# A change to a kernel

A Trainium2 kernel in raw Bass. Each change is traced through the code before it is run; then its result is given, and at the end why.

## The inputs

The reference program's inputs, by name, type and shape:

~~~text
x: float32 [16, 128, 256]
ctx_1024: float32 [16, 128, 256]
mask_BxS2_bf0: bool [16, 128]
L0_attn_ln1_g: float32 [256]
L0_attn_ln1_b: float32 [256]
L0_attn_w_qkv: float32 [256, 768]
L0_attn_b_qkv: float32 [768]
L0_attn_w_out: float32 [256, 256]
L0_attn_b_out: float32 [256]
L0_attn_ln2_g: float32 [256]
L0_attn_ln2_b: float32 [256]
L0_attn_w1: float32 [256, 1024]
L0_attn_b1: float32 [1024]
L0_attn_w2: float32 [1024, 256]
L0_attn_b2: float32 [256]
L0_xattn_Wq: float32 [256, 256]
L0_xattn_bq: float32 [256]
L0_xattn_Wk: float32 [256, 256]
L0_xattn_bk: float32 [256]
L0_xattn_Wv: float32 [256, 256]
L0_xattn_bv: float32 [256]
L0_xattn_Wo: float32 [256, 256]
L0_xattn_bo: float32 [256]
L0_ffn_norm1_w: float32 [256]
L0_ffn_norm2_w: float32 [256]
L0_ffn_wq: float32 [256, 256]
L0_ffn_wk: float32 [256, 256]
L0_ffn_wv: float32 [256, 256]
L0_ffn_wo: float32 [256, 256]
L0_ffn_router_w: float32 [256, 8]
L0_ffn_sh_gate: float32 [256, 512]
L0_ffn_sh_up: float32 [256, 512]
L0_ffn_sh_down: float32 [512, 256]
L0_ffn_e_gate: float32 [8, 256, 512]
L0_ffn_e_up: float32 [8, 256, 512]
L0_ffn_e_down: float32 [8, 512, 256]
L1_attn_WQ: float32 [16, 16, 256]
L1_attn_WK: float32 [16, 16, 256]
L1_attn_WV: float32 [16, 16, 256]
L1_attn_WO: float32 [256, 256]
L1_attn_gamma: float32 [256]
L1_attn_beta: float32 [256]
L1_xattn_Wq: float32 [256, 256]
L1_xattn_bq: float32 [256]
L1_xattn_Wk: float32 [256, 256]
L1_xattn_bk: float32 [256]
L1_xattn_Wv: float32 [256, 256]
L1_xattn_bv: float32 [256]
L1_xattn_Wo: float32 [256, 256]
L1_xattn_bo: float32 [256]
L1_ffn_gate_w: float32 [16, 256]
L1_ffn_gate_b: float32 [16]
L1_ffn_We1: float32 [16, 256, 128]
L1_ffn_be1: float32 [16, 128]
L1_ffn_We2: float32 [16, 128, 256]
L1_ffn_be2: float32 [16, 256]
L1_ffn_We3: float32 [16, 256, 128]
L1_ffn_be3: float32 [16, 128]
L1_ffn_ws1: float32 [256, 256]
L1_ffn_bs1: float32 [256]
L1_ffn_ws2: float32 [256, 256]
L1_ffn_bs2: float32 [256]
L1_ffn_ws3: float32 [256, 256]
L1_ffn_bs3: float32 [256]
~~~

## The kernel

This version passes the check below. Parts that the changes do not touch are left out, as marked.

~~~python
import numpy as np
import concourse.bass as bass
from concourse import mybir
from contextlib import ExitStack
P = 128
D = 256
KC = D // P
NT = 16
H = 16
HD = D // H
HB = 4
NG = H // HB
VW = 32
HC = P // HD
BIG = 1e30
FAR = 3e38
W_QKV, W_O = 0, KC * 3 * D
W_COLS = W_O + KC * D
ATT0, XATT0, ATT1, RET, XATT1 = range(5)
CROSS = (XATT0, XATT1)
ROTARY = (XATT0, RET)
TWO_NORMS = (ATT0, ATT1)
BRANCH = (ATT0, ATT1)
OUT_BIAS = (ATT0, XATT0, XATT1)
MLP, MOE0, MOE1 = range(3)
F_EXPERTS = {MLP: 2, MOE0: 9, MOE1: 18}
F_CHUNKS = {MLP: 4, MOE0: 4, MOE1: 1}
F_ROUTED = {MLP: 0, MOE0: 8, MOE1: 16}
GROUPS, GT = 4, 4
GN = GT * P
# ... lines 31 to 37 left out
def f_cols(f):
    c, gates = F_CHUNKS[f], 1 if f == MLP else 2
    return gates * KC * c * P + c * D + (c * gates if f != MOE0 else 0)
# ... lines 41 to 83 left out
PER_TILE = {"scores_out": (NG,) * 5, "p_sub": (NG, NG, NG, 0, NG), "probs": (NG, NG, NG, 0, NG),
            "pT_out": (NG, NG, NG, 0, NG), "pT_sb": (NG, NG, NG, 0, NG), "ret_sb": (0, 0, 0, NG, 0),
            "dve_ln": (2, 1, 1, 1, 1), "dve_sm": (2 * NG, NG, NG, 0, NG),
# ... lines 87 to 89 left out
        return PER_TILE[name][l]
    return int(l in SOME.get(name, range(5)))
def reached(name, tile, k=None):
    per = increments(name, tile.l)
# ... lines 94 to 110 stand in the diff
        router = sb("router", [P, KC, 8 + 16])
        gate_b = sb("gate_b", [P, 16])
        be2 = sb("be2", [18, D])
        pad_u8 = sb("pad_u8", [P, NT, P], u8)
        id_bf = sb("id_bf", [P, P], bf16)
        mask_bf = sb("mask_bf", [P, 2, P], bf16)
        pad_bf = sb("pad_bf", [P, 2, P], bf16)
        half_neg = sb("half_neg", [P, H])
        stats = sb("stats", [P, 2, 6])
# ... lines 120 to 143 stand in the diff
        sc = sb("sc", [P, NT, 16])
        pairs = sb("pairs", [P, NT * 4, 6])
        top = sb("top", [P, NT, 8])
        grp = sb("grp", [P, NT, 8])
        idx = sb("idx", [P, NT, 8], u32)
        idx_f = sb("idx_f", [P, NT, 2])
        w12 = sb("w12", [P, NT, 4])
        hot = sb("hot", [P, NT, 16])
# ... lines 152 to 160 stand in the diff
        head_mask = const[:, C_HEAD:C_HEAD + HC]
        iota = const[:, C_IOTA:C_IOTA + 16]
        def vec(name, c):
            return vecs[:, VEC.index(name), c:c + 1]
        def row(name):
            return rows[:, ROW.index(name), :]
        S = {}
        def sem(name):
            if name not in S:
                S[name] = ctx.enter_context(nc.semaphore(name))
            return S[name]
# ... lines 172 to 180 stand in the diff
                eng.wait_ge(S[name], reached(name, tile, k))
        def wait_apart(eng, *waits):
            for name, n in waits:
                eng.wait_ge(S[name], n)
            eng.sem_inc(S["passed"], 1)
        def n_reached(name, f, t, k=None):
            per = {"dve_n": 1}.get(name, 1)
            layers = {"n_base": (MLP, MOE0), "lg_out": (MOE0, MOE1), "lg_sb": (MOE0, MOE1)}.get(name, (MLP, MOE0, MOE1))
            return t * per + NT * per * sum(1 for g in layers if g < f) + (per if k is None else k)
        def pipeline(eng, layers, step):
            first, end = NT * layers[0], NT * (layers[-1] + 1)
# ... lines 192 to 201 left out
        def norm_pipeline(eng, step):
            for s in range(-1, 3):
                step({d: (s + d, (s + d) % 2) for d in (-1, 0, 1) if 0 <= s + d < NT})
            with eng.Fori(0, 6) as i:
                for j in range(2):
                    step({d: (i * 2 + (3 + j + d), (3 + j + d) % 2) for d in (-1, 0, 1)})
            for s in range(15, 17):
                step({d: (s + d, (s + d) % 2) for d in (-1, 0, 1) if 0 <= s + d < NT})
# ... lines 210 to 216 stand in the diff
                        body(i * 2 + (1 + j), (1 + j) % 2)
            else:
                pairs_ = 0
            for e in range(1 + 2 * pairs_, n):
                body(e, e % 2)
        def before(f):
# ... lines 223 to 238 stand in the diff
        def tiles_of(l, t):
            return Tile(l, t, t % 2)
        def at_tile(t):
            return bass.ds(t, 1)
        def columns(t):
            return bass.ds(t * P, P)
        LAST = {MLP: ATT0, MOE0: ATT1, MOE1: XATT1}
# ... lines 246 to 257 stand in the diff
            sp.dma_start(router[:], A["router"].rearrange("p (c e) -> p c e", c=KC)).then_inc(S["late_in"], 16)
# ... lines 259 to 278 stand in the diff
                        wait(sp, "v_out", at[2].back(2))
                        src = A["ctxT"][at[2].t] if isinstance(at[2].t, int) else \
# ... lines 281 to 294 stand in the diff
        def _(pool):
            pool.wait_ge(S["const_in"], 48)
            for ins in (nc.gpsimd.memset(half_neg[:], -0.5), nc.gpsimd.memset(va[:], 1.0), nc.gpsimd.memset(grp[:], -FAR),
                        nc.gpsimd.memset(comb[:], 1.0), nc.gpsimd.tensor_copy(id_bf[:], ident),
                        nc.gpsimd.tensor_copy(mask_bf[:, 0], const[:, C_CAUSAL:C_CAUSAL + P]),
                        nc.gpsimd.tensor_copy(mask_bf[:, 1], const[:, C_BAND:C_BAND + P])):
                ins.then_inc(S["setup"], 1)
            pool.wait_ge(S["setup"], 7)
            def inverse_root(tile, which, p):
                var_, eps = ("var1", 1e-5) if which == 0 else ("var2", 1e-6 if tile.l == ATT1 else 1e-5)
                wait_apart(pool, (var_, reached(var_, tile)))
                nc.gpsimd.tensor_scalar(eps_sum[:, p], mv[:, p, 1:2], eps, None, ALU.add).then_inc(S["pool_r"], 1)
                wait(pool, "pool_r", tile, which + 1)
                nc.gpsimd.tensor_tensor(rstd[:, p, which:which + 1], eps_sum[:, p], half_neg[:, 0:1],
                                        ALU.pow).then_inc(S["rstd1" if which == 0 else "rstd2"], 1)
            def keys(tile):
                p = tile.p
                if tile.l in ROTARY:
                    r = const[:, C_ROT:C_DECAY].rearrange("p (l s m k) -> p l s m k", l=2, s=2, m=2 * KC)[:, ROTARY.index(tile.l)]
                    wait(pool, "qk_sb", tile)
                    nc.gpsimd.tensor_tensor(qk_cos[:], qk[:, p], r[:, 0], ALU.mult).then_inc(S["pool_m"], 1)
                    wait(pool, "swapped", tile)
                    nc.gpsimd.tensor_tensor(qk_swap[:], qk_swap[:], r[:, 1], ALU.mult).then_inc(S["pool_m"], 1)
                    wait(pool, "pool_m", tile, 2)
                    nc.gpsimd.tensor_tensor(qk[:, p], qk_cos[:], qk_swap[:], ALU.add).then_inc(S["pool_m"], 1)
                if tile.l == XATT0:
                    two = tile.back(2)
                    if two is not None:
                        wait_apart(pool, ("scores_out", reached("scores_out", two)))
                    nc.gpsimd.tensor_copy(pad_bf[:, p:p + 1], pad_u8[:, at_tile(tile.t), :]).then_inc(S["pad_in"], 1)
                    wait_apart(pool, ("pad_in", reached("pad_in", tile)))
                    nc.gpsimd.tensor_scalar(pad_bf[:, p], pad_bf[:, p], -BIG, None, ALU.mult).then_inc(S["pad_mask"], 1)
            def base(tile):
                if tile.l == RET:
                    return
                t = at_tile(tile.t)
                wait_apart(pool, ("u_norm", reached("u_norm", tile)))
                dst = r_all if tile.l in BRANCH else x_all
                src = u[:, tile.p:tile.p + 1] if tile.l in BRANCH else x_all[:, t]
                if tile.l == ATT1:
                    nc.gpsimd.tensor_copy(dst[:, t], src).then_inc(S["base_sb"], 1)
                else:
# ... lines 337 to 342 stand in the diff
                    nc.gpsimd.tensor_scalar(gn[:, tile.p, 1], gn[:, tile.p, 0], 1.0 / HD, 1e-5, ALU.mult,
                                            ALU.add).then_inc(S["gn_eps"], 1)
                    wait(pool, "gn_eps", tile)
# ... lines 346 to 356 stand in the diff
                        t, p = at[1]
                        wait_apart(pool, ("n_var", n_reached("n_var", f, t)))
                        per, eps = (1.0 / D, 1e-6) if f == MOE0 else (1.0, 1e-5)
                        nc.gpsimd.tensor_scalar(eps_sum[:, p], mv[:, p, 1:2], per, eps, ALU.mult,
                                                ALU.add).then_inc(S["pool_n"], 1)
                        pool.wait_ge(S["pool_n"], n_reached("pool_n", f, t))
                        nc.gpsimd.tensor_tensor(rstd[:, p, 0:1], eps_sum[:, p], half_neg[:, 0:1], ALU.pow).then_inc(S["n_rstd"], 1)
                    if 0 in at:
# ... lines 365 to 388 stand in the diff
            def scores(tile, groups):
                p, last = tile.p, tile.back(1)
                mask = {ATT0: mask_bf[:, 0:1], XATT0: pad_bf[:, p:p + 1], XATT1: mask_bf[:, 1:2]}.get(tile.l)
                stationary = KC if tile.l == RET else 0
                for g in groups:
# ... lines 394 to 397 left out
                    if last is not None:
                        wait(pe, "ret_sb" if last.l == RET else "pT_sb", last, g + 1)
# ... lines 400 to 405 left out
            def turn_in(tile):
# ... lines 407 to 409 left out
                src = v if tile.l in TWO_NORMS else u
# ... lines 411 to 413 left out
            def turn_out(tile, at):
# ... lines 415 to 418 left out
                for c in range(KC):
                    last = tr(ps[:, B_T, D + c * P:D + (c + 1) * P], o[:, tile.p, c * P:(c + 1) * P], ident)
                last.then_inc(S["oT_out"], 1)
            def last_of(tile):
# ... lines 423 to 429 stand in the diff
                if tile.l in CROSS:
                    pe.wait_ge(S["ctx_in%d" % p], (tile.t - p) * 8 + 16 + 16 * (NT // 2) * CROSS.index(tile.l))
                wait(pe, "qk_sb", tile.back(1))
                wait(pe, "x_done", tile.back(3))
                kv = ctxT if tile.l in CROSS else hT
                for m in range(2 * KC):
                    for c in range(KC):
                        src = hT if m < KC else kv
                        last = mm(ps[:, B_QK, m * P:(m + 1) * P], w[:, c, m * P:(m + 1) * P], src[:, p, c, :],
                                  start=(c == 0), stop=(c == KC - 1))
                last.then_inc(S["qk_out"], 1)
                wait(pe, "va_sb", tile.back(1))
                for c in range(KC):
# ... lines 443 to 449 stand in the diff
                    wait(pe, "x_done", tile.back(1))
                for c in range(KC):
                    last = mm(ps[:, B_QK, 0:D], oT[:, tile.p, c, :], w[:, c, :], start=(c == 0), stop=(c == KC - 1))
                last.then_inc(S["y_out"], 1)
            def turn_probs(tile, g):
                if tile.l != RET:
                    wait(pe, "probs", tile, g + 1)
# ... lines 457 to 459 left out
            def weigh_values(tile, g):
# ... lines 461 to 463 left out
                wait(pe, "ret_sb" if tile.l == RET else "pT_sb", tile, g + 1)
# ... lines 465 to 500 left out
            def norm_stage(f):
                def step(at):
# ... lines 503 to 510 left out
                    if -1 in at and f != MLP:
# ... lines 512 to 514 left out
                        if not (isinstance(t, int) and t == 0):
                            pe.wait_ge(S["lg_sb"], n_reached("lg_sb", f, t - 1))
                        for c in range(KC):
                            last = mm(ps[:, B_O, 0:F_ROUTED[f]], hT[:, p, c, :], w[:, c, :], start=(c == 0), stop=(c == KC - 1))
                        last.then_inc(S["lg_out"], 1)
                wait(pe, "x_done", tiles_of(LAST[f], NT - 1))
                norm_pipeline(pe, step)
            def expert_biases():
                pe.wait_ge(S["gate_done"], 2)
                for g in range(GROUPS):
                    if g:
                        pe.wait_ge(S["comb_sb"], g)
                    for j in range(GT):
                        last = tr(ps[0:18, B_T, j * P:(j + 1) * P], comb[:, g * GT + j, :], ident)
                    last.then_inc(S["comb_out"], 1)
                    pe.wait_ge(S["comb_sb"], g + 1)
                    if g:
                        pe.wait_ge(S["bias_done"], GT * g)
                    for j in range(GT):
                        last = mm(ps[:, B_QK + j // 2, (j % 2) * D:(j % 2 + 1) * D], combT[:, j, :], be2[:], start=True, stop=True)
# ... lines 535 to 568 stand in the diff
                        up(e, p, g)
                        if g:
                            down(e, p, g - 1)
                        elif not (isinstance(e, int) and e == 0):
                            down(e - 1, 1 - p, GROUPS - 1)
                pe.wait_ge(S["fT_sb"], NT * (f + 1))
                if f != MLP:
                    pe.wait_ge(S["lg_sb"], NT * f)
                if f == MOE1:
                    pe.wait_ge(S["bias_done"], NT)
# ... lines 579 to 581 left out
                pe.wait_ge(S["acc_done"], units("acc_done", f, n_e, GROUPS - 1, GT))
            pe.wait_ge(S["const_in"], 48)
            pe.wait_ge(S["setup"], 7)
# ... lines 585 to 596 left out
        def _(act):
            def copy(dst, src, scale=None, bias=None):
                if scale is None and bias is None:
                    return nc.scalar.activation(dst, src, ACT.Copy)
                return nc.scalar.activation(dst, src, ACT.Identity, scale=1.0 if scale is None else scale,
                                            bias=0.0 if bias is None else bias)
# ... lines 603 to 675 left out
            def norm_stage(f):
                def step(at):
                    if 0 in at:
                        t, p = at[0]
                        act.wait_ge(S["n_out"], n_reached("n_out", f, t))
                        if not isinstance(t, int) or t >= 2:
                            act.wait_ge(S["fT_sb"], n_reached("fT_sb", f, t - 2))
                            if f != MLP:
                                act.wait_ge(S["lg_out"], n_reached("lg_out", f, t - 2))
                        if f == MOE1:
                            last = copy(hT[:, p].rearrange("p c k -> p (c k)"), ps[:, B_T, 0:D])
                        else:
                            for c in range(KC):
                                last = copy(hT[:, p, c], ps[:, B_T, c * P:(c + 1) * P], vec("ln2_g" if f == MLP else "n2_w", c),
# ... lines 690 to 695 stand in the diff
                nc.scalar.activation(sc[:, :, 0:E], pr[:, :, 0:E], ACT.Exp).then_inc(S["act_gate"], 1)
# ... lines 697 to 724 stand in the diff
            pipeline(act, (ATT0,), step)
            norm_stage(MLP)
            feed_forward(MLP)
            pipeline(act, (XATT0, ATT1), step)
            norm_stage(MOE0)
            gate(MOE0)
            feed_forward(MOE0)
# ... lines 732 to 734 left out
            for g in range(GROUPS):
                act.wait_ge(S["comb_out"], g + 1)
                if g:
                    act.wait_ge(S["bias_out"], g)
                copy(combT.rearrange("p j k -> p (j k)"), ps[0:18, B_T, :]).then_inc(S["comb_sb"], 1)
            feed_forward(MOE1)
        @block.vector
        def _(dve):
            tt, ts, stt = nc.vector.tensor_tensor, nc.vector.tensor_scalar, nc.vector.scalar_tensor_tensor
# ... lines 744 to 756 left out
                    wait(dve, "x_done", Tile(l - 1, t, tile.p))
                moments(x_tile(t), tile.p, "var1", "dve_ln", reached("dve_ln", tile, 1))
            def x_tile(t):
                return x_all[:, t] if isinstance(t, int) else x_all[:, at_tile(t)].rearrange("p a d -> p (a d)")
# ... lines 761 to 811 left out
            def values(tile):
# ... lines 813 to 815 left out
                dst = va[:, p, :, 0:HD]
                src = ps[:, B_V, 0:D].rearrange("p (h d) -> p h d", h=H)
# ... lines 818 to 822 left out
            def swap(tile):
                if tile.l in ROTARY:
                    prev = tile.back(1)
                    free = [("pool_m", reached("pool_m", prev, 3))] if prev is not None and prev.l in ROTARY else []
                    wait_apart(dve, ("qk_sb", reached("qk_sb", tile)), *free)
                    nc.vector.stream_shuffle(qk_swap[:], qk[:, tile.p], [i ^ 1 for i in range(32)]).then_inc(S["swapped"], 1)
            def keys(tile):
                if tile.l in ROTARY:
                    wait(dve, "pool_m", tile, 3)
                wait(dve, "qk_sb", tile)
                wait(dve, "scores_out", tile.back(1))
                src = qk[:, tile.p, 0:KC] if tile.l == RET else qk[:, tile.p, KC:2 * KC]
                for j in range(HC):
                    last = ts(km[:, :, j, :], src, head_mask[:, j:j + 1], None, ALU.mult)
                last.then_inc(S["km_sb"], 1)
# ... lines 838 to 870 left out
            def residual(tile):
                dst = (r_tile if tile.l in BRANCH else x_tile)(tile.t)
# ... lines 873 to 906 left out
            def norm_stage(f):
                def step(at):
                    src = x_tile if f == MOE1 else r_tile
                    if 1 in at:
                        t, p = at[1]
                        if f == MOE0:
                            if not isinstance(t, int) or t >= 2:
                                dve.wait_ge(S["n_out"], n_reached("n_out", f, t - 2))
                            tt(v[:, p], src(t), src(t), ALU.mult).then_inc(S["n_sq"], 1)
                            dve.wait_ge(S["n_sq"], t + 1)
                            nc.vector.tensor_reduce(mv[:, p, 1:2], v[:, p], AX.X, ALU.add).then_inc(S["n_var"], 1)
                        else:
                            moments(src(t), p, "n_var", "dve_n", (f // 2) * NT + t + 1)
                    if 0 in at:
                        t, p = at[0]
                        dve.wait_ge(S["n_rstd"], n_reached("n_rstd", f, t))
                        if not isinstance(t, int) or t >= 2:
                            dve.wait_ge(S["n_out"], n_reached("n_out", f, t - 2))
                        if f == MOE0:
                            ins = ts(v[:, p], src(t), rstd[:, p, 0:1], None, ALU.mult)
# ... lines 927 to 940 stand in the diff
                chain[0] += 1
                dve.wait_ge(S["gate"], chain[0])
            def over(a, n):
                return a.unsqueeze(2).to_broadcast([P, NT, n])
            def softmax(f):
                E = F_ROUTED[f]
                L, pe_, se = lg[:, :, 0:E], pr[:, :, 0:E], sc[:, :, 0:E]
                dve.wait_ge(S["lg_sb"], NT * f)
                link(nc.vector.tensor_reduce(red[:], L, AX.X, ALU.max))
                tt(pe_, L, over(red[:], E), ALU.subtract).then_inc(S["gate_p"], 1)
                dve.wait_ge(S["act_gate"], 1 if f == MOE0 else 3)
# ... lines 952 to 979 left out
            def gate_moe1():
# ... lines 981 to 999 left out
                tt(comb[:, :, 0:16], hot[:], pr[:], ALU.mult).then_inc(S["gate_done"], 1)
                dve.wait_ge(S["gate_done"], 2)
            def expert_biases():
                for g in range(GROUPS):
                    dve.wait_ge(S["bias_out"], g + 1)
                    for j in range(GT):
                        x = x_all[:, g * GT + j]
                        tt(x, ps[:, B_QK + j // 2, (j % 2) * D:(j % 2 + 1) * D], x, ALU.add).then_inc(S["bias_done"], 1)
                dve.wait_ge(S["bias_done"], NT)
            def feed_forward(f):
                n = F_CHUNKS[f]
# ... lines 1011 to 1029 stand in the diff
                        dve.wait_ge(S["down_out"], units("down_out", f, e, g, j + 1))
                        if not (isinstance(e, int) and e == 0):
                            dve.wait_ge(S["acc_done"], units("acc_done", f, e - 1, g, j + 1))
                        y = ps[:, 4 + j, 0:D]
                        if f == MLP:
                            ins = tt(x_all[:, t], y, x_all[:, t], ALU.add)
                        else:
                            ins = stt(out=x_all[:, t], in0=y, scalar=comb_e[:, p, t:t + 1], in1=x_all[:, t], op0=ALU.mult, op1=ALU.add)
                        ins.then_inc(S["acc_done"], 1)
                def body(e, p):
                    if f != MLP:
# ... lines 1041 to 1048 stand in the diff
                            add(e, p, g - 1)
                        elif not (isinstance(e, int) and e == 0):
                            add(e - 1, 1 - p, GROUPS - 1)
                if f != MOE1:
                    dve.wait_ge(S["n_base"], NT * (f + 1))
                experts(dve, f, body)
                n_e = F_EXPERTS[f] - 1
                add(n_e, n_e % 2, GROUPS - 1)
                dve.wait_ge(S["acc_done"], units("acc_done", f, n_e, GROUPS - 1, GT))
            dve.wait_ge(S["const_in"], 48)
            dve.wait_ge(S["setup"], 7)
# ... lines 1060 to 1062 left out
            dve.wait_ge(S["late_in"], 80)
# ... lines 1064 to 1072 left out
def kernel(**inputs):
# ... lines 1074 to 1083 left out
    w_att = np.stack([
# ... lines 1085 to 1109 left out
    ctxT = a["ctx_1024"].transpose(0, 2, 1).reshape(NT, KC, P, P).transpose(0, 2, 1, 3).reshape(NT, P, KC * P)
# ... lines 1111 to 1115 left out
    A = {k[3:]: nc.dram_tensor(k, v.shape, mybir.dt.from_np(v.dtype), kind="ExternalInput").ap() for k, v in arrays.items()}
    A["out"] = nc.dram_tensor("out_0", (NT, P, D), mybir.dt.float32, kind="ExternalOutput").ap()
# ... lines 1118 to 1120 left out
~~~

## The check

Each version is built for the chip and then run in the instruction-level simulator with its race detector on. The run must end, and the outputs must be finite and agree with the reference within bounds. A version can fail by a data race, a semaphore race, a deadlock, NaN or inf, wrong values, a read of memory that it has not written, or a refusal by the build. The simulator fills memory that was never written with NaN and refuses most reads of bytes that still belong to an earlier tile.

## Change 1, to the kernel above

~~~diff
--- before.py
+++ after.py
@@ -94,17 +94,13 @@
     base = sum(increments(name, l) * NT for l in range(tile.l))
     return tile.t * per + (base + (per if k is None else k))
 def build(nc, A):
-    f32, bf16, u32, u8 = mybir.dt.float32, mybir.dt.bfloat16, mybir.dt.uint32, mybir.dt.uint8
+    f32, f32r, bf16, u32, u8 = mybir.dt.float32, mybir.dt.float32r, mybir.dt.bfloat16, mybir.dt.uint32, mybir.dt.uint8
     ALU, ACT, AX = mybir.AluOpType, mybir.ActivationFunctionType, mybir.AxisListType
     ctx = ExitStack()
     with ctx:
         def sb(name, shape, dt=f32):
             return ctx.enter_context(nc.sbuf_tensor(name, shape, dt))
         x_all = sb("x_all", [P, NT, D])
-        r_all = sb("r_all", [P, NT, D])
-        fT = sb("fT", [P, KC, NT * P])
-        w_att = sb("w_att", [P, 5, W_COLS])
-        w_ffn = sb("w_ffn", [P, 2, f_cols(MOE0)])
         const = sb("const", [P, C_COLS])
         vecs = sb("vecs", [P, len(VEC), KC])
         rows = sb("rows", [P, len(ROW), D])
@@ -120,24 +116,19 @@
         mv = sb("mv", [P, 2, 2])
         rstd = sb("rstd", [P, 2, 2])
         eps_sum = sb("eps_sum", [P, 2, 1])
-        u = sb("u", [P, 2, D])
         v = sb("v", [P, 2, D])
         hT = sb("hT", [P, 2, KC, P])
-        ctxT = sb("ctxT", [P, 2, KC, P])
-        qk = sb("qk", [P, 2, 2 * KC, P])
-        qk_swap = sb("qk_swap", [P, 2 * KC, P])
-        qk_cos = sb("qk_cos", [P, 2 * KC, P])
-        km = sb("km", [P, KC, HC, P])
         va = sb("va", [P, 2, H, VW])
         negmax = sb("negmax", [P, 2, H])
         zmax = sb("zmax", [P, 2, H])
-        wide = sb("wide", [P, 2, 4 * GN])
         den = sb("den", [P, 2, H])
         gn = sb("gn", [P, 2, 3, H])
         gsq = sb("gsq", [P, D])
-        o = sb("o", [P, 2, D])
-        oT = sb("oT", [P, 2, KC, P])
         sumT = sb("sumT", [P, 4 * P])
+        fT_hi = sb("fT_hi", [P, NT, KC, P], f32r)
+        w_hi = sb("w_hi", [P, 2, f_cols(MOE0)], f32r)
+        w_lo = sb("w_lo", [P, 2, f_cols(MOE0)], f32r)
+        f_bias = sb("f_bias", [P, 2, 4])
         act_sb = sb("act_sb", [P, 2, GN])
         lg = sb("lg", [P, NT, 16])
         pr = sb("pr", [P, NT, 16])
@@ -152,9 +143,31 @@
         comb = sb("comb", [P, NT, 18])
         comb_e = sb("comb_e", [P, 2, NT])
         red = sb("red", [P, NT])
+        w_odd = sb("w_odd", [P, W_COLS])
+        with ExitStack() as shared:
+            def at_attention(name, shape):
+                return shared.enter_context(nc.sbuf_tensor(name, shape, f32))
+            r_all = at_attention("r_all", [P, NT, D])
+            w_even = at_attention("w_even", [P, W_COLS])
+            o = at_attention("o", [P, 2, D])
+            oT = at_attention("oT", [P, 2, KC, P])
+            probs_all = at_attention("probs_all", [P, H * P])
+            probsT_all = at_attention("probsT_all", [P, H * P])
+            km = at_attention("km", [P, KC, HC, P])
+            qk = at_attention("qk", [P, 2, 2 * KC, P])
+            u = at_attention("u", [P, 2, D])
+            ctxT = at_attention("ctxT", [P, 2, KC, P])
+            qk_swap = at_attention("qk_swap", [P, 2 * KC, P])
+            qk_cos = at_attention("qk_cos", [P, 2 * KC, P])
+        fT_lo = sb("fT_lo", [P, NT, KC, P], f32r)
+        w_raw = sb("w_raw", [P, f_cols(MOE0)])
+        hid_hi = sb("hid_hi", [P, 2, 4, GN], f32r)
+        hid_lo = sb("hid_lo", [P, 2, 4, GN], f32r)
+        h_tmp = sb("h_tmp", [P, 2, GN])
+        w_of = (w_even, w_odd)
         combT = sumT[0:18, :].rearrange("e (j k) -> e j k", j=GT)
-        probs = wide[:, 0, :].rearrange("p (g h k) -> p g h k", g=NG, h=HB)
-        probsT = wide[:, 1, :].rearrange("p (g h k) -> p g h k", g=NG, h=HB)
+        probs = probs_all[:].rearrange("p (g h k) -> p g h k", g=NG, h=HB)
+        probsT = probsT_all[:].rearrange("p (g h k) -> p g h k", g=NG, h=HB)
         ps = ctx.enter_context(nc.psum_tensor("ps", [P, 8, 512], f32))
         B_O, B_T, B_QK, B_V = 4, 5, 6, 7
         ident = const[:, C_ID:C_ID + P]
@@ -172,9 +185,9 @@
         for name in ("var1 rstd1 u_norm var2 rstd2 v_norm base_sb uT_out hT_sb qk_out v_out qk_sb swapped km_sb va_sb "
                      "scores_out p_sub probs pT_out pT_sb ret_sb pv_out zero_exp o_norm oT_out oT_sb y_out x_done "
                      "sum_sb sum_out ctx_in0 ctx_in1 pad_mask pad_in gn_var gn_rstd zmax_sb gn_eps dve_ln dve_sm dve_o pool_r pool_m "
-                     "n_sq n_var n_rstd n_norm n_base n_out n_sb fT_sb lg_out lg_sb dve_n pool_n "
-                     "x_in0 x_in1 x_in2 x_in3 const_in late_in w_att0 w_att1 w_att2 w_att3 w_att4 w_ffn0 w_ffn1 setup passed gate gate_p gate_done comb_out comb_sb bias_out bias_done "
-                     "gate_out up_out act_done hid_done down_out acc_done comb_e_sb act_gate stored").split():
+                     "n_sq n_var n_rstd n_norm n_base n_out n_sb fT_hi_sb fT_sb lg_out lg_sb dve_n pool_n "
+                     "x_in0 x_in1 x_in2 x_in3 const_in late_in w_att0 w_att1 w_att2 w_att3 w_att4 w_raw_in f_bias_sb w_hi_sb w_lo_sb setup passed gate gate_p gate_done comb_out comb_sb bias_out bias_done "
+                     "gate_out up_out act_done h_done hi_done hid_done down_out acc_done comb_e_sb act_gate stored").split():
             sem(name)
         def wait(eng, name, tile, k=None):
             if tile is not None:
@@ -210,7 +223,7 @@
         def experts(eng, f, body):
             n = F_EXPERTS[f]
             body(0, 0)
-            pairs_ = (n - 1) // 2
+            pairs_ = (n - 2) // 2
             if pairs_ > 1:
                 with eng.Fori(0, pairs_) as i:
                     for j in range(2):
@@ -223,16 +236,13 @@
             return sum(F_EXPERTS[g] for g in range(f))
         def buffer(f, p):
             return (before(f) + p) % 2
-        def weights_in(eng, f, e, p):
-            b = buffer(f, p)
-            if isinstance(e, int):
-                eng.wait_ge(S["w_ffn%d" % b], 16 * ((before(f) + e - b) // 2 + 1))
-            else:
-                eng.wait_ge(S["w_ffn%d" % b], (e - p) * 8 + 16 * ((before(f) + p - b) // 2 + 1))
+        def weights_reached(f, e):
+            return e + (before(f) + 1)
         def units(name, f, e, g, k):
             def per(fl):
                 c = F_CHUNKS[fl]
-                return {"gate_out": c, "up_out": 0 if fl == MLP else c, "act_done": c, "hid_done": 0 if fl == MLP else c,
+                return {"gate_out": c, "up_out": 0 if fl == MLP else c, "act_done": c, "h_done": 0 if fl == MLP else c,
+                        "hi_done": c, "hid_done": c,
                         "down_out": GT, "acc_done": GT}[name]
             base = sum(per(fl) * F_EXPERTS[fl] * GROUPS for fl in range(f))
             return e * (per(f) * GROUPS) + (base + per(f) * g + k)
@@ -246,12 +256,14 @@
         block = ctx.enter_context(nc.Block())
         @block.sync
         def _(sp):
+            def load_attention(l):
+                sp.dma_start(w_of[l % 2][:], A["w_att"][l]).then_inc(S["w_att%d" % l], 16)
             xv = A["x"].rearrange("s t d -> t s d")
             sp.dma_start(x_all[:, 0:GT, :], xv[:, 0:GT, :]).then_inc(S["x_in0"], 16)
             sp.dma_start(const[:, 0:C_ROT], A["const"][:, 0:C_ROT]).then_inc(S["const_in"], 16)
             sp.dma_start(vecs[:], A["vecs"].rearrange("p (v c) -> p v c", c=KC)).then_inc(S["const_in"], 16)
             sp.dma_start(rows[:], A["rows"].rearrange("a (r d) -> a r d", d=D).to_broadcast([P, len(ROW), D])).then_inc(S["const_in"], 16)
-            sp.dma_start(w_att[:, ATT0, :], A["w_att"][ATT0]).then_inc(S["w_att0"], 16)
+            load_attention(ATT0)
             for g in range(1, GROUPS):
                 sp.dma_start(x_all[:, g * GT:(g + 1) * GT, :], xv[:, g * GT:(g + 1) * GT, :]).then_inc(S["x_in%d" % g], 16)
             sp.dma_start(const[:, C_ROT:C_COLS], A["const"][:, C_ROT:C_COLS]).then_inc(S["late_in"], 16)
@@ -259,20 +271,18 @@
             sp.dma_start(gate_b[:], A["gate_b"].to_broadcast([P, 16])).then_inc(S["late_in"], 16)
             sp.dma_start(be2[:], A["be2"]).then_inc(S["late_in"], 16)
             sp.dma_start(pad_u8[:], A["pad"].rearrange("(a s) k -> a s k", a=1).to_broadcast([P, NT, P])).then_inc(S["late_in"], 16)
-            for l in range(1, 5):
-                sp.dma_start(w_att[:, l, :], A["w_att"][l]).then_inc(S["w_att%d" % l], 16)
+            load_attention(XATT0)
             def load_experts(f):
                 def load(e, p):
-                    if not isinstance(e, int) or before(f) + e >= 2:
-                        if isinstance(e, int) and e < 2:
-                            q = f - 1
-                            sp.wait_ge(S["down_out"], units("down_out", q, F_EXPERTS[q] - 2 + e, GROUPS - 1, GT))
-                        else:
-                            sp.wait_ge(S["down_out"], units("down_out", f, e - 2, GROUPS - 1, GT))
+                    if isinstance(e, int) and e == 0:
+                        wait(sp, "x_done", tiles_of(LAST[f], NT - 1))
+                    else:
+                        sp.wait_ge(S["w_lo_sb"], weights_reached(f, e - 1))
                     src = A["w_f%d" % f]
                     src = src[e] if isinstance(e, int) else src[bass.ds(e, 1)].rearrange("a p n -> (a p) n")
-                    sp.dma_start(w_ffn[:, buffer(f, p), 0:f_cols(f)], src).then_inc(S["w_ffn%d" % buffer(f, p)], 16)
-                return load
+                    sp.dma_start(w_raw[:, 0:f_cols(f)], src).then_inc(S["w_raw_in"], 16)
+                experts(sp, f, load)
+                sp.wait_ge(S["acc_done"], units("acc_done", f, F_EXPERTS[f] - 1, GROUPS - 1, GT))
             def load_ctx(layers):
                 def step(at):
                     if 2 in at and at[2].l in CROSS:
@@ -281,14 +291,17 @@
                             A["ctxT"][bass.ds(at[2].t, 1)].rearrange("a p n -> (a p) n")
                         sp.dma_start(ctxT[:, at[2].p].rearrange("p c k -> p (c k)"), src).then_inc(S["ctx_in%d" % at[2].p], 16)
                 pipeline(sp, layers, step)
-            experts(sp, MLP, load_experts(MLP))
+            load_experts(MLP)
+            load_attention(ATT1)
             load_ctx((XATT0, ATT1))
-            experts(sp, MOE0, load_experts(MOE0))
+            wait(sp, "x_done", tiles_of(XATT0, NT - 1))
+            load_attention(RET)
+            load_experts(MOE0)
+            load_attention(XATT1)
             load_ctx((RET, XATT1))
-            experts(sp, MOE1, load_experts(MOE1))
+            load_experts(MOE1)
             out = A["out"].rearrange("s t d -> t s d")
             for g in range(GROUPS):
-                sp.wait_ge(S["acc_done"], units("acc_done", MOE1, F_EXPERTS[MOE1] - 1, g, GT))
                 sp.dma_start(out[:, g * GT:(g + 1) * GT, :], x_all[:, g * GT:(g + 1) * GT, :]).then_inc(S["stored"], 16)
             sp.wait_ge(S["stored"], 16 * GROUPS)
         @block.gpsimd
@@ -337,6 +350,8 @@
                     b = {ATT0: "bo0", XATT0: "xbo", XATT1: "ybo"}[tile.l]
                     nc.gpsimd.tensor_tensor(dst[:, t], src, row(b).unsqueeze(1), ALU.add).then_inc(S["base_sb"], 1)
             def step(at):
+                if 1 in at:
+                    keys(at[1])
                 if -1 in at and at[-1].l == RET:
                     tile = at[-1]
                     wait_apart(pool, ("gn_var", reached("gn_var", tile)))
@@ -346,11 +361,9 @@
                     nc.gpsimd.tensor_tensor(gn[:, tile.p, 2], gn[:, tile.p, 1], half_neg[:], ALU.pow).then_inc(S["gn_rstd"], 1)
                 if 3 in at:
                     inverse_root(at[3], 0, at[3].p)
-                    base(at[3])
                     if at[3].l in TWO_NORMS:
                         inverse_root(at[3], 1, at[3].p)
-                if 1 in at:
-                    keys(at[1])
+                    base(at[3])
             def norm_stage(f):
                 def step(at):
                     if 1 in at:
@@ -365,24 +378,33 @@
                         t, p = at[0]
                         tt = at_tile(t)
                         wait_apart(pool, ("n_sb", n_reached("n_sb", f, t)))
-                        nc.gpsimd.tensor_copy(fT[:, :, columns(t)], hT[:, p]).then_inc(S["fT_sb"], 1)
+                        nc.gpsimd.tensor_copy(fT_hi[:, tt], hT[:, p:p + 1]).then_inc(S["fT_hi_sb"], 1)
                         if f == MLP:
-                            nc.gpsimd.tensor_tensor(x_all[:, tt], x_all[:, tt], r_all[:, tt], ALU.add).then_inc(S["gate_p"], 1)
                             wait_apart(pool, ("gate_p", t + 1))
                             nc.gpsimd.tensor_tensor(x_all[:, tt], x_all[:, tt], row("b2").unsqueeze(1), ALU.add).then_inc(S["n_base"], 1)
-                        if f == MOE0:
-                            nc.gpsimd.tensor_tensor(x_all[:, tt], x_all[:, tt], r_all[:, tt], ALU.add).then_inc(S["n_base"], 1)
                 wait(pool, "x_done", tiles_of(LAST[f], NT - 1))
                 norm_pipeline(pool, step)
+            def split_weights(f):
+                def body(e, p):
+                    if isinstance(e, int) and e == F_EXPERTS[f] - 1:
+                        return
+                    b, n = buffer(f, 1 - p), f_cols(f)
+                    pool.wait_ge(S["w_hi_sb"], weights_reached(f, e + 1))
+                    nc.gpsimd.tensor_tensor(w_lo[:, b, 0:n], w_raw[:, 0:n], w_hi[:, b, 0:n].bitcast(f32),
+                                            ALU.subtract).then_inc(S["w_lo_sb"], 1)
+                experts(pool, f, body)
             pipeline(pool, (ATT0,), step)
             norm_stage(MLP)
+            split_weights(MLP)
             pool.wait_ge(S["late_in"], 80)
             pool.wait_ge(S["acc_done"], units("acc_done", MLP, F_EXPERTS[MLP] - 1, GROUPS - 1, GT))
             pipeline(pool, (XATT0, ATT1), step)
             norm_stage(MOE0)
+            split_weights(MOE0)
             pool.wait_ge(S["acc_done"], units("acc_done", MOE0, F_EXPERTS[MOE0] - 1, GROUPS - 1, GT))
             pipeline(pool, (RET, XATT1), step)
             norm_stage(MOE1)
+            split_weights(MOE1)
         @block.tensor
         def _(pe):
             mm, tr = nc.tensor.matmul, nc.tensor.transpose
@@ -423,7 +445,7 @@
                 return tiles_of({ATT0: ATT0, XATT0: ATT1, ATT1: ATT1}.get(tile.l, XATT1), NT - 1)
             def project(tile):
                 p = tile.p
-                w = w_att[:, tile.l, W_QKV:W_O].rearrange("p (c n) -> p c n", c=KC)
+                w = w_of[tile.l % 2][:, W_QKV:W_O].rearrange("p (c n) -> p c n", c=KC)
                 if isinstance(tile.t, int) and tile.t == 0:
                     pe.wait_ge(S["w_att%d" % tile.l], 16)
                 wait(pe, "hT_sb", tile)
@@ -443,7 +465,7 @@
                     last = mm(ps[:, B_V, 0:D], kv[:, p, c, :], w[:, c, 2 * D:3 * D], start=(c == 0), stop=(c == KC - 1))
                 last.then_inc(S["v_out"], 1)
             def out_project(tile, at):
-                w = w_att[:, tile.l, W_O:W_COLS].rearrange("p (c n) -> p c n", c=KC)
+                w = w_of[tile.l % 2][:, W_O:W_COLS].rearrange("p (c n) -> p c n", c=KC)
                 wait(pe, "oT_sb", tile)
                 wait(pe, "qk_sb", at[1] if 1 in at else last_of(tile))
                 if 1 not in at:
@@ -535,34 +557,39 @@
                     last.then_inc(S["bias_out"], 1)
             def feed_forward(f):
                 n = F_CHUNKS[f]
-                ready = "act_done" if f == MLP else "hid_done"
+                def three(out, parts, first, last):
+                    for k, (a, b) in enumerate(parts):
+                        ins = mm(out, a, b, start=first and k == 0, stop=last and k == 2)
+                    return ins
                 def up(e, p, g):
-                    w = w_ffn[:, buffer(f, p), :]
+                    b = buffer(f, p)
                     if g == 0:
-                        weights_in(pe, f, e, p)
+                        pe.wait_ge(S["w_lo_sb"], weights_reached(f, e))
                     for fc in range(n):
                         q = g * n + fc
-                        for which, name, free in ((0, "gate_out", "act_done"), (1, "up_out", "hid_done"))[:1 if f == MLP else 2]:
+                        for which, name, free in ((0, "gate_out", "act_done"), (1, "up_out", "h_done"))[:1 if f == MLP else 2]:
                             before_two = units(free, f, e, g, fc + 1 - 2)
                             if not (isinstance(before_two, int) and before_two <= 0):
                                 pe.wait_ge(S[free], before_two)
                             for c in range(KC):
                                 at = (which * KC + c) * n * P + fc * P
-                                last = mm(ps[:, 2 * which + q % 2, :], w[:, at:at + P], fT[:, c, g * GN:(g + 1) * GN],
-                                          start=(c == 0), stop=(c == KC - 1))
+                                wh, wl = w_hi[:, b, at:at + P], w_lo[:, b, at:at + P]
+                                xh, xl = fT_hi[:, g * GT:(g + 1) * GT, c, :], fT_lo[:, g * GT:(g + 1) * GT, c, :]
+                                last = three(ps[:, 2 * which + q % 2, :].rearrange("p (t k) -> p t k", t=GT),
+                                             ((wh, xh), (wh, xl), (wl, xh)), c == 0, c == KC - 1)
                             last.then_inc(S[name], 1)
                 def down(e, p, g):
-                    w = w_ffn[:, buffer(f, p), :]
+                    b = buffer(f, p)
                     at = (1 if f == MLP else 2) * KC * n * P
-                    hid = wide[:, g % 2, :].rearrange("p (c k) -> p c k", c=4)
-                    pe.wait_ge(S[ready], units(ready, f, e, g, n))
+                    pe.wait_ge(S["hid_done"], units("hid_done", f, e, g, n))
                     for j in range(GT):
                         free = units("acc_done", f, e, g, j + 1 - GT)
                         if not (isinstance(free, int) and free <= 0):
                             pe.wait_ge(S["acc_done"], free)
                         for fc in range(n):
-                            last = mm(ps[:, 4 + j, 0:D], hid[:, fc, j * P:(j + 1) * P], w[:, at + fc * D:at + (fc + 1) * D],
-                                      start=(fc == 0), stop=(fc == n - 1))
+                            hh, hl = hid_hi[:, g % 2, fc, j * P:(j + 1) * P], hid_lo[:, g % 2, fc, j * P:(j + 1) * P]
+                            wh, wl = w_hi[:, b, at + fc * D:at + (fc + 1) * D], w_lo[:, b, at + fc * D:at + (fc + 1) * D]
+                            last = three(ps[:, 4 + j, 0:D], ((hh, wh), (hh, wl), (hl, wh)), fc == 0, fc == n - 1)
                         last.then_inc(S["down_out"], 1)
                 def body(e, p):
                     for g in range(GROUPS):
@@ -690,6 +717,7 @@
                                             vec("ln2_b", c) if f == MLP else None)
                         last.then_inc(S["n_sb"], 1)
                 norm_pipeline(act, step)
+                high_weights(f, 0, 0, 0, 1)
             def gate(f):
                 E = F_ROUTED[f]
                 act.wait_ge(S["gate_p"], NT + (1 if f == MOE0 else 3))
@@ -697,28 +725,48 @@
                 if f == MOE0:
                     act.wait_ge(S["gate_p"], NT + 2)
                     nc.scalar.activation(w12[:, :, 1:2], w12[:, :, 0:1], ACT.Exp).then_inc(S["act_gate"], 1)
+            def high_weights(f, e, p, piece, pieces):
+                b, n = buffer(f, p), f_cols(f)
+                if piece == 0:
+                    act.wait_ge(S["w_raw_in"], e * 16 + 16 * (before(f) + 1))
+                    if not isinstance(e, int) or e >= 2:
+                        act.wait_ge(S["down_out"], units("down_out", f, e - 2, GROUPS - 1, GT))
+                    if f != MOE0:
+                        k = F_CHUNKS[f] * (1 if f == MLP else 2)
+                        copy(f_bias[:, b, 0:k], w_raw[:, n - k:n]).then_inc(S["f_bias_sb"], 1)
+                step_ = n // pieces
+                last = copy(w_hi[:, b, piece * step_:(piece + 1) * step_], w_raw[:, piece * step_:(piece + 1) * step_])
+                if piece == pieces - 1:
+                    last.then_inc(S["w_hi_sb"], 1)
             def feed_forward(f):
                 n = F_CHUNKS[f]
                 def body(e, p):
+                    last_expert = isinstance(e, int) and e == F_EXPERTS[f] - 1
                     for g in range(GROUPS):
                         for fc in range(n):
                             q = g * n + fc
                             act.wait_ge(S["gate_out"], units("gate_out", f, e, g, fc + 1))
                             src = ps[:, q % 2, :]
-                            b = KC * P * n + n * D if f == MLP else 2 * KC * P + D
-                            bias = w_ffn[:, buffer(f, p), b + fc:b + fc + 1]
+                            bias = f_bias[:, buffer(f, p), fc:fc + 1]
+                            free = "hid_done" if f == MLP else "h_done"
+                            used = units(free, f, e, g, fc + 1 - 2)
+                            if not (isinstance(used, int) and used <= 0):
+                                act.wait_ge(S[free], used)
                             if f == MLP:
-                                used = units("down_out", f, e, g, 0) - GT
-                                if fc == 0 and not (isinstance(used, int) and used <= 0):
-                                    act.wait_ge(S["down_out"], used)
-                                nc.scalar.activation(wide[:, g % 2, fc * GN:(fc + 1) * GN], src, ACT.Gelu,
-                                                     bias=bias).then_inc(S["act_done"], 1)
+                                nc.scalar.activation(h_tmp[:, q % 2, :], src, ACT.Gelu, bias=bias).then_inc(S["act_done"], 1)
+                                act.wait_ge(S["act_done"], units("act_done", f, e, g, fc + 1))
                             else:
-                                used = units("hid_done", f, e, g, fc + 1 - 2)
-                                if not (isinstance(used, int) and used <= 0):
-                                    act.wait_ge(S["hid_done"], used)
                                 nc.scalar.activation(act_sb[:, q % 2, :], src, ACT.Silu,
                                                      bias=bias if f == MOE1 else 0.0).then_inc(S["act_done"], 1)
+                                act.wait_ge(S["h_done"], units("h_done", f, e, g, fc + 1))
+                            used = units("down_out", f, e, g, 0) - GT
+                            if fc == 0 and not (isinstance(used, int) and used <= 0):
+                                act.wait_ge(S["down_out"], used)
+                            copy(hid_hi[:, g % 2, fc], h_tmp[:, q % 2, :]).then_inc(S["hi_done"], 1)
+                        if g in (1, 2) and not last_expert:
+                            high_weights(f, e + 1, 1 - p, g - 1, 2)
+                if f != MOE0:
+                    act.wait_ge(S["f_bias_sb"], 1 if f == MLP else F_EXPERTS[MLP] + 1)
                 experts(act, f, body)
                 act.wait_ge(S["acc_done"], units("acc_done", f, F_EXPERTS[f] - 1, GROUPS - 1, GT))
             act.wait_ge(S["const_in"], 48)
@@ -927,14 +975,24 @@
                         else:
                             ins = ts(v[:, p], src(t), mv[:, p, 0:1], rstd[:, p, 0:1], ALU.subtract, ALU.mult)
                         ins.then_inc(S["n_norm"], 1)
+                        if f != MOE1:
+                            tt(x_tile(t), x_tile(t), src(t), ALU.add).then_inc(S["gate_p" if f == MLP else "n_base"], 1)
+                    if -1 in at:
+                        t, p = at[-1]
+                        dve.wait_ge(S["fT_hi_sb"], n_reached("fT_hi_sb", f, t))
+                        one = (lambda a: a[:, t]) if isinstance(t, int) else \
+                            (lambda a: a[:, at_tile(t)].rearrange("p a c k -> p (a c) k"))
+                        tt(one(fT_lo), hT[:, p], one(fT_hi).bitcast(f32), ALU.subtract).then_inc(S["fT_sb"], 1)
                     if -1 in at and f != MLP:
-                        t, p = at[-1]
                         E = F_ROUTED[f]
                         dve.wait_ge(S["lg_out"], n_reached("lg_out", f, t))
                         dst = lg[:, t, 0:E] if isinstance(t, int) else lg[:, at_tile(t), 0:E].rearrange("p a e -> p (a e)")
                         nc.vector.tensor_copy(dst, ps[:, B_O, 0:E]).then_inc(S["lg_sb"], 1)
                 wait(dve, "x_done", tiles_of(LAST[f], NT - 1))
                 norm_pipeline(dve, step)
+                b, n = buffer(f, 0), f_cols(f)
+                dve.wait_ge(S["w_hi_sb"], weights_reached(f, 0))
+                tt(w_lo[:, b, 0:n], w_raw[:, 0:n], w_hi[:, b, 0:n].bitcast(f32), ALU.subtract).then_inc(S["w_lo_sb"], 1)
             chain = [0]
             def link(ins):
                 ins.then_inc(S["gate"], 1)
@@ -1011,19 +1069,18 @@
                 def hidden(e, p, g):
                     for fc in range(n):
                         q = g * n + fc
-                        dst = wide[:, g % 2, fc * GN:(fc + 1) * GN]
-                        dve.wait_ge(S["up_out"], units("up_out", f, e, g, fc + 1))
-                        dve.wait_ge(S["act_done"], units("act_done", f, e, g, fc + 1))
-                        used = units("down_out", f, e, g, 0) - GT
-                        if fc == 0 and not (isinstance(used, int) and used <= 0):
-                            dve.wait_ge(S["down_out"], used)
-                        if f == MOE0:
-                            ins = tt(dst, ps[:, 2 + q % 2, :], act_sb[:, q % 2, :], ALU.mult)
-                        else:
-                            b = 2 * KC * P + D + 1
-                            ins = stt(out=dst, in0=ps[:, 2 + q % 2, :], scalar=w_ffn[:, buffer(f, p), b:b + 1],
-                                      in1=act_sb[:, q % 2, :], op0=ALU.add, op1=ALU.mult)
-                        ins.then_inc(S["hid_done"], 1)
+                        h = h_tmp[:, q % 2, :]
+                        if f != MLP:
+                            dve.wait_ge(S["up_out"], units("up_out", f, e, g, fc + 1))
+                            dve.wait_ge(S["act_done"], units("act_done", f, e, g, fc + 1))
+                            if f == MOE0:
+                                ins = tt(h, ps[:, 2 + q % 2, :], act_sb[:, q % 2, :], ALU.mult)
+                            else:
+                                ins = stt(out=h, in0=ps[:, 2 + q % 2, :], scalar=f_bias[:, buffer(f, p), 1:2],
+                                          in1=act_sb[:, q % 2, :], op0=ALU.add, op1=ALU.mult)
+                            ins.then_inc(S["h_done"], 1)
+                        dve.wait_ge(S["hi_done"], units("hi_done", f, e, g, fc + 1))
+                        tt(hid_lo[:, g % 2, fc], h, hid_hi[:, g % 2, fc].bitcast(f32), ALU.subtract).then_inc(S["hid_done"], 1)
                 def add(e, p, g):
                     for j in range(GT):
                         t = g * GT + j
@@ -1041,8 +1098,7 @@
                         src = comb[:, :, e:e + 1] if isinstance(e, int) else comb[:, :, bass.ds(e, 1)]
                         nc.vector.tensor_copy(comb_e[:, p].unsqueeze(2), src).then_inc(S["comb_e_sb"], 1)
                     for g in range(GROUPS):
-                        if f != MLP:
-                            hidden(e, p, g)
+                        hidden(e, p, g)
                         if g:
                             if g == 1 and f != MLP:
                                 dve.wait_ge(S["comb_e_sb"], e + (before(f) - F_EXPERTS[MLP] + 1))
~~~

### Trace

1. Hunks in order.
- `build` gains f32r. `r_all`, `w_att`, `w_ffn`, `wide`, `u`, `qk`, `qk_swap`, `qk_cos`, `km`, `o`, `oT`, `ctxT` and `fT` leave the flat list.
- `fT_hi`, `w_hi`, `w_lo`, `f_bias` and `w_odd` are added. A scope `shared` closes before `fT_lo`, `w_raw`, `hid_hi`, `hid_lo` and `h_tmp` are allocated.
- New semaphores are `fT_hi_sb`, `w_raw_in`, `f_bias_sb`, `w_hi_sb`, `w_lo_sb`, `h_done`, `hi_done`.
- `experts` uses `(n - 2) // 2`. `weights_reached` and `units` change.
- SP gets two attention weight buffers and one raw expert buffer.
- Pool moves `keys` first and `base` last, loses the `r_all` adds, and gains `split_weights`.
- PE uses `three` products. Act gains `high_weights` and the hi copies. DVE gains the x+r add, `fT_lo`, the first `w_lo`, and `hid_lo`.

2. Space. `f_cols(MOE0)` is 2048+1024 = 3072 and `W_COLS` is 2048. Removed bytes per partition: 16384+16384+40960+24576+2048+2048+4096+2048+2048+8192+16384+2048+2048 = 139264. Added: 16384+24576+24576+32+8192 = 73760, plus the shared region. Its first group is 16384+8192+2048+2048+8192+8192+8192+4096+4·2048 = 65536, and its second is 16384+12288+16384+16384+4096 = 65536. Growth is 32 bytes, so no sum is needed.

3. Assuming the same region is reused in order, the overlays are `fT_lo` on `r_all`; `w_raw` on `w_even`, `o`, `oT`; `hid_hi` on the two probs buffers; `hid_lo` on `km`, `qk`, `u`, `ctxT`; `h_tmp` on `qk_swap`, `qk_cos`. Each needs its own check.

4. Does `fT_lo` destroy `r_all` too soon? Tile t of both is 1024 bytes at the same offset. DVE reads `r_all[t]` in moments, in the normalisation and in `tt(x_tile(t), x_tile(t), src(t), ALU.add)`, all by step t. It writes `fT_lo[t]` at `-1`, in step t+1, on the same FIFO queue and after `fT_hi_sb`. Pool's former reads are gone. At t=0, 7 and 15 the order is the same, so nothing is lost.

5. Does `w_raw` overwrite live attention weights? Load 0 runs after `wait(sp, "x_done", tiles_of(LAST[f], NT - 1))`; LAST is ATT0, ATT1, XATT1, all even. The last residual follows the last `y_out`. The reverse direction has SP's final `acc_done` wait before `load_attention(ATT1)` and `load_attention(XATT1)`. RET goes to `w_odd` after XATT0's last `x_done`. Both directions are ordered.

6. `load_ctx` also follows that `acc_done`. Act, PE, DVE and Pool each wait for the last `acc_done` before the next attention pipeline, so `hid_lo` and `h_tmp` are dead by then. In the other direction PE waits `x_done` before `gate_out`, which gates act's first `h_tmp` or `hid_hi` write.

7. Expert trips. MLP n=2 gives e=0,1. MOE0 n=9 gives pairs 3: loop 1..6, then 7,8. MOE1 n=18 gives pairs 8: loop 1..16, then 17. The last expert is always an int, so the last-expert tests work.

8. Weight handshake. `w_raw_in` for expert e is 16e+16(before+1); MOE0 e=0 waits 48, the third load. The load of e+1 waits `w_lo_sb` = e+before+1. Pool in body e waits `w_hi_sb` for e+1, and DVE makes e=0. Could the two incrementers of `w_lo_sb` race? Pool's first increment needs act's e=1 high copy, made after a `gate_out` that PE issues only after DVE's increment. The counts are ordered.

9. Buffer reuse. Act's piece 0 for e+1 waits `down_out` of e-1, group 3. PE issues that down in body e at g=0, before act reaches g=1; its `hid_done` and `acc_done` needs come from earlier DVE work. No cycle appears. Piece sizes 1026, 1536 and 385 divide exactly.

10. `f_bias` read after write on act: only the first expert waits `f_bias_sb`. For e=1 the read follows `gate_out`, hence `w_lo_sb`, hence `w_hi_sb`, incremented by a later copy on act. The Trainium skill says ScalarE is strict FIFO, and a semaphore separates write from read. Columns `n-k` are 2048 and 768, as the old offsets. MOE1's first wait is 3 = 2+1.

11. Hidden trips. MLP q=0: act writes `h_tmp[0]`, waits `act_done` 1, copies `hid_hi`; DVE waits `hi_done` 1 and subtracts. At q=2 act waits `hid_done` 1. For MOE, DVE writes h, act waits `h_done`, then DVE waits `hi_done`, which also closes DVE's own read after write. At q=2 DVE has passed `hi_done` for q=0. At group 2 `down_out` must be 4, which frees slot 0. MOE1 with n=1 gives q=g and keeps parity across experts. PE's `up_out` waits `h_done` two back, whose MLP share is 0 as `units` says.

12. Norm stage. `fT_sb` now follows both the Pool and the DVE read of `hT`, so act's t-2 wait covers both. DVE in step s waits `fT_hi_sb` of s-1, made by Pool in step s-1; act's tile s-1 needs `fT_sb` of s-3. No ring forms. `gate_p` still gets 16 increments, now from DVE, and `n_base` 16 per layer.

13. Operands. f32r tensors are written by act copies, Pool copy or subtract and DVE subtract, and read elsewhere through `bitcast(f32)`. Matmul pairs are both f32r; the output view is [128,4,128], 512 fp32, one bank. Banks 0–3 and 4–7 keep their uses. Three products drop only the low-by-low term, so values should hold. Rounding bounds of f32r are not something the Trainium skill states.

14. Pool's reorder. Could `keys(at[1])` first hang Pool? It waits `qk_sb` and `swapped` of tile at 1 before giving `gn_rstd` of -1 or `rstd1` of 3. If DVE waits for those before `swap(at[1])`, a cycle forms. Act's and DVE's step bodies are left out, so the order is undecided. Printed PE lines do not close a ring: `project` needs `x_done` of back(3), `qk_sb` and `va_sb` of back(1), all from earlier steps. The pad wait is on `scores_out` of back(2), also earlier.

15. Forecast. No printed line yields a fault. The riskiest new access is `fT_lo` over `r_all`, closed by DVE order and `fT_hi_sb`. The remaining doubt is a hang from Pool's new order, which unseen DVE lines decide. A pass is the likelier result.

Verdict before the run: it passes the check (chance of passing: 71 in 100).

### Result

The version failed with a data race.

~~~text
RaceCondition: Single-core race (core 0)
WRITE(fT_lo) without proper synchronization with prior op READ(r_all) which is DVE instruction #587, but this WRITE is only synchronized with DVE instructions through #586.
Prior Instruction I-12099 : DVE TensorTensor out=[dt.float32@x_all_set:R[DVE_tmp_12100][[4096, 128], [1, 256]]] in=[dt.float32@x_all_set:R[DVE_tmp_12100][[4096, 128], [1, 256]], dt.float32@r_all_set:R[DVE_tmp_12051][[4096, 128], [1, 256]]] op=AluOpType.add  update:S[gate_p]++1
Current Instruction I-12113 : DVE TensorTensor wait:S[fT_hi_sb]>=15 out=[dt.float32r@fT_lo_set+3584:[[4096, 128], [1, 256]]] in=[dt.float32@hT_set:[[512, 128], [1, 256]], dt.float32@fT_hi_set+3584:[[4096, 128], [1, 256]]] op=AluOpType.subtract  update:S[fT_sb]++1
~~~

## Trying a fix

The message pairs DVE #587, the add that reads `r_all`, with the `fT_lo` write at +3584, tile 14 (14 × 256). The write waits `fT_hi_sb` >= 15, which orders DVE only through #586. In step 14 the instruction just before the add is the normalisation that increments `n_norm`, so the chain to `fT_hi_sb` likely starts there. Before step 15, DVE's own waits inside the next `moments` likely covered the add; steps 15 and 16 have no tile at 1, so tiles 14 and 15 stay open. The change overlaid `fT_lo` on `r_all` and put the add after `n_norm`. One repair is to make `fT_hi_sb` cover the add. Issuing it before the normalisation does so for MLP and MOE0, every tile, without a new wait.

~~~diff
--- before.py
+++ after.py
@@ -971,4 +971,6 @@
                         if not isinstance(t, int) or t >= 2:
                             dve.wait_ge(S["n_out"], n_reached("n_out", f, t - 2))
+                        if f != MOE1:
+                            tt(x_tile(t), x_tile(t), src(t), ALU.add).then_inc(S["gate_p" if f == MLP else "n_base"], 1)
                         if f == MOE0:
                             ins = ts(v[:, p], src(t), rstd[:, p, 0:1], None, ALU.mult)
@@ -976,6 +978,4 @@
                             ins = ts(v[:, p], src(t), mv[:, p, 0:1], rstd[:, p, 0:1], ALU.subtract, ALU.mult)
                         ins.then_inc(S["n_norm"], 1)
-                        if f != MOE1:
-                            tt(x_tile(t), x_tile(t), src(t), ALU.add).then_inc(S["gate_p" if f == MLP else "n_base"], 1)
                     if -1 in at:
                         t, p = at[-1]
~~~

The normalisation becomes #587 and the add #586, so the same chain through `fT_hi_sb` covers both reads of `r_all`, for tiles 14 and 15 too. The add writes only `x_all`, which the normalisation does not read in MLP or MOE0. No count, wait or byte changes, so no new deadlock arises. What remains is a later fault hidden so far, in the expert hand-offs or in the bounds on values with f32r. Chance of passing: 80 in 100.

The patched version passed the check.

The pass confirms that the moved add closes the reported race and that the check finds no second fault behind it; the patched version was not run on a chip. The patch cures the fault for the check and keeps every part of the change. It gives up only the old issue order: `n_norm` now follows the add. A DVE wait on `gate_p`, or `n_base` for MOE0, before the `fT_lo` write is another place to mend. That `n_norm` feeds `fT_hi_sb` rests on left-out PE lines, and that a wait inside `moments` covered the earlier tiles in MLP rests on the left-out body of `moments`.

## Why change 1 failed

The rule, from the message, is that DVE issue order does not order a read before a later overwrite: without an explicit drain between them, the overwrite has to be ordered, by its own wait or through a chain of waits on other engines, after an increment of the last reader or of a later compute instruction on that engine. Before the change `r_all` and `fT` were separate tensors and Pool did the add, so no write met this read.

The Trainium skill's PSUM page calls VectorE's queue strict FIFO, and two DVE instructions of tile 15 stand between the add and the write to tile 14.

On a chip. Only the checker objects to this; by the code and the pages no harm to the result on a chip follows (not run).

The trace in hindsight. Step 4 went wrong. It asked exactly the right question about `r_all` and `fT_lo`, then closed it with "on the same FIFO queue and after `fT_hi_sb`", taking queue order as completion and the semaphore as covering the add. The add's own increment, `gate_p` for MLP, is waited for in this norm stage only by Pool, after the `fT_hi` copy.

"At t=0, 7 and 15 the order is the same" holds for issue order alone and misses the drain steps, where the `1 in at` branch disappears. Step 15 of the trace repeats the error by naming this access as closed by DVE order.

Step 14's doubt about a hang is not borne out: the patched version keeps Pool's order. The byte totals in step 2 and the overlays in step 3 recount correctly.

To carry over. When a new buffer takes over another's bytes and one engine both reads the old and writes the new, find an explicit drain between the two, or a wait before the write that cannot pass, directly or through a chain of other engines' waits, until the last reader's own increment, or that of a later compute instruction on that engine, has come. Check this also in the pipeline's drain steps, where a stage's waits drop out.
